# A change to a kernel

A Trainium2 kernel in raw Bass for eight cores. Each change is traced through the code before it is run; then its result is given, and at the end why.

## The inputs

From the reference program:

~~~python
kernel_name = 'mk_prb_d1_jaxref_2048_1448e3'
def setup_inputs(seed: int = 0):
    np.random.seed(seed)
    _w = jnp.asarray
    def _L0_attn_setup():
        import jax, jax.numpy as jnp
        import numpy as np
        B, T, D, S = (8, 4096, 2048, 64)
        key = jax.random.key(seed)
        ks = jax.random.split(key, 7)
        sd_in = 1.0 / np.sqrt(D)
        sd_s = 1.0 / np.sqrt(S)
        x = jax.random.normal(ks[0], (B, T, D), jnp.float32)
        Wa = jax.random.uniform(ks[1], (S, D), jnp.float32, -sd_in, sd_in)
        ba = jax.random.uniform(ks[2], (S,), jnp.float32, -sd_in, sd_in)
        Wb = jax.random.uniform(ks[3], (S, D), jnp.float32, -sd_in, sd_in)
        bb = jax.random.uniform(ks[4], (S,), jnp.float32, -sd_in, sd_in)
        Wout = jax.random.uniform(ks[5], (D, S), jnp.float32, -sd_s, sd_s)
        bout = jax.random.uniform(ks[6], (D,), jnp.float32, -sd_s, sd_s)
        return {'x': x, 'Wa': Wa, 'ba': ba, 'Wb': Wb, 'bb': bb, 'Wout': Wout, 'bout': bout}
    _L0_attn_in = _L0_attn_setup()
    def _L0_ffn_setup():
        import jax, jax.numpy as jnp
        import numpy as np
        B, S, D_IN, D_OUT = (4, 2048, 2048, 2048)
        EPS = 1e-10
        key = jax.random.key(seed)
        kx, kw, kb = jax.random.split(key, 3)
        x = jax.random.normal(kx, (B, S, D_IN), dtype=jnp.float32)
        weight = jax.random.normal(kw, (D_OUT, D_IN), dtype=jnp.float32) * 0.02
        bias = jax.random.normal(kb, (D_OUT,), dtype=jnp.float32) * 0.02
        return {'x': x, 'weight': weight, 'bias': bias}
    _L0_ffn_in = _L0_ffn_setup()
    _d = {
        "L0_attn_x": _L0_attn_in["x"],
        "L0_attn_Wa": _L0_attn_in["Wa"],
        "L0_attn_ba": _L0_attn_in["ba"],
        "L0_attn_Wb": _L0_attn_in["Wb"],
        "L0_attn_bb": _L0_attn_in["bb"],
        "L0_attn_Wout": _L0_attn_in["Wout"],
        "L0_attn_bout": _L0_attn_in["bout"],
        "L0_ffn_weight": _L0_ffn_in["weight"],
        "L0_ffn_bias": _L0_ffn_in["bias"],
    }
    _x0 = _d["L0_attn_x"]
    _d["L0_attn_x"] = jax.random.normal(jax.random.fold_in(jax.random.key(seed), 1), (8, 4096, 2048), dtype=_x0.dtype)
    del _x0
    return _d
~~~

## The kernel

This version passes the check below.

~~~python
import numpy as np
from contextlib import ExitStack
import concourse.bass as bass
import concourse.mybir as mybir
from concourse.bass_utils import run_bass_kernel_spmd
F32 = mybir.dt.float32
BF16 = mybir.dt.bfloat16
F16 = mybir.dt.float16
I32 = mybir.dt.int32
I16 = mybir.dt.int16
AF = mybir.ActivationFunctionType
OP = mybir.AluOpType
AX = mybir.AxisListType
T, D, S = 4096, 2048, 64
TT = 128
NT = T // TT
NCH = D // 128
NQ = 4
QW = D // NQ
NBANK = 6
NP = NT // 2
HD = D // 2
HC = NCH // 2
NSX = 6
MAGIC = 0x5F3759DF
INV_WN = 1.0 / (D * D)
EPS_W = 1e-10
EPS_LN = 1e-5
ABS_ACT = [c for c in range(NCH - 1) if c % 2 == 0]
ABS_DVE = [c for c in range(NCH - 1) if c % 2 == 1]
N_AA = len(ABS_ACT) + 2
N_AD = len(ABS_DVE) + 2
RND_DVE = [0, 4, 8, 12, 15]
RND_ACT = [c for c in range(NCH) if c not in RND_DVE]
PLAIN = ([(1, 2)] + [(0, q) for q in range(NQ)] + [(1, 0), (1, 1), (1, 3)]
         + [(2, q) for q in range(NQ)] + [(3, 2), (3, 3), (3, 0), (3, 1)])
NPL = len(PLAIN)
NFIRST = 7
PBANK = [6] + [i % NBANK for i in range(NPL - 1)]
SLOTS = [("X", "A11", "B11", None, 0, 0), ("Z", "A12", "B21", "ha0", 0, 0),
         ("X", "S2", "T2", None, 1, 0), ("Y", "S3", "T3", None, 1, 1),
         ("X", "S1", "T1", "hb1", 1, 1), ("Y", "A22", "T4", "hb0", 1, 0),
         ("X", "S4", "B22", "hd", 0, 1)]
NSL = 2 * len(SLOTS)
def unit_no(p, k):
    return NPL + NSL * (p - 2) + k + 1
def last_use(t):
    if t < 4:
        return 1 + max(i for i, (tt, _) in enumerate(PLAIN) if tt == t)
    return unit_no(t // 2, 3 if t % 2 == 0 else 11)
ORD = list(range(8)) + [t for n in range(4, NP) for t in (2 * n + 1, 2 * n)]
POS = {t: i for i, t in enumerate(ORD)}
TURNED = 6
def normed(t, half):
    return POS[t] + 1 if t < TURNED else TURNED + 2 * (POS[t] - TURNED) + half + 1
def build():
    nc = bass.Bass("TRN2", target_bir_lowering=False)
    x_d = nc.dram_tensor("x", [T, D], F32, kind="ExternalInput").ap()
    wt_d = nc.dram_tensor("wt", [D, D], F32, kind="ExternalInput").ap()
    wab_d = nc.dram_tensor("wab", [128, NCH * 128], F32, kind="ExternalInput").ap()
    bab_d = nc.dram_tensor("bab", [128, 1], F32, kind="ExternalInput").ap()
    wo_d = nc.dram_tensor("wo", [S, D], F32, kind="ExternalInput").ap()
    bo_d = nc.dram_tensor("bo", [1, D], F32, kind="ExternalInput").ap()
    bi_d = nc.dram_tensor("bi", [1, D], F32, kind="ExternalInput").ap()
    idn_d = nc.dram_tensor("idn", [128, 128], F16, kind="ExternalInput").ap()
    y_d = nc.dram_tensor("y", [T, D], F32, kind="ExternalOutput").ap()
    with ExitStack() as est:
        e = est.enter_context
        def sb(name, shape, dt):
            return e(nc.sbuf_tensor(name, shape, dt))
        def sem(name):
            return e(nc.semaphore(name))
        wbuf = sb("wbuf", [128, NCH * D], F32)
        wab = sb("wab_s", [128, NCH * 128], BF16)
        wocv = sb("wocv", [65, D], BF16)
        sx = sb("sx", [128, NSX * D], F32)
        xnT = sb("xnT", [128, 4 * D], F16)
        hA = sb("hA", [65, 4 * TT], BF16)
        hD = sb("hD", [128, 2 * TT], BF16)
        sa = sb("sa", [64, 2 * TT], F32)
        sb0 = sb("sb0", [64, 2 * TT], F32)
        hs = sb("hs", [64, 2 * TT], F32)
        h_in = sb("h_in", [64, 1], F32)
        bab = sb("bab_s", [128, 1], F32)
        sidn = sb("sidn", [128, 128], F16)
        ones = sb("ones", [128, 128], F32)
        acc = sb("acc", [128, N_AA + N_AD], F32)
        tot = sb("tot", [128, 1], F32)
        scl = sb("scl", [128, 1], F32)
        inv = sb("inv", [128, 1], F32)
        ninv = sb("ninv", [128, 1], F32)
        bst = sb("bst", [128, 2 * 24], F32)
        mv = sb("mv", [128, 4 * 2], F32)
        msq = sb("msq", [128, 2], F32)
        uu = sb("uu", [128, 2], F32)
        yr = sb("yr", [128, 4], F32)
        p1r = sb("p1r", [128, 4], F32)
        nmr = sb("nmr", [128, 4], F32)
        magic = sb("magic", [128, 2], I32)
        two_i = sb("two_i", [128, 2], I32)
        shi = sb("shi", [128, 2], I32)
        pu = e(nc.psum_tensor("pu", [128, NBANK * QW], F32))
        pt = e(nc.psum_tensor("pt", [128, QW], F32))
        pab = e(nc.psum_tensor("pab", [128, 512], F32))
        s_x = [sem(f"s_x{i}") for i in range(NSX)]
        s_st = [sem(f"s_st{i}") for i in range(NSX)]
        s_w = [sem(f"s_w{c}") for c in range(NCH)]
        s_wl = sem("s_wl")
        s_idn = sem("s_idn")
        s_bab = sem("s_bab")
        s_bo = sem("s_bo")
        s_bi = sem("s_bi")
        s_wabl = sem("s_wabl")
        s_wol = sem("s_wol")
        s_wo2 = sem("s_wo2")
        s_brow = sem("s_brow")
        s_ms = sem("s_ms")
        s_aa = sem("s_aa")
        s_ad = sem("s_ad")
        s_sum = sem("s_sum")
        s_inv = sem("s_inv")
        s_hrow = sem("s_hrow")
        s_rnd = sem("s_rnd")
        s_rnv = sem("s_rnv")
        s_tern = sem("s_tern")
        s_T = sem("s_T")
        s_S = sem("s_S")
        s_mv = sem("s_mv")
        s_stats = sem("s_stats")
        s_xnb = sem("s_xnb")
        s_tr = sem("s_tr")
        s_xnT = sem("s_xnT")
        s_dt = [sem(f"s_dt{h}") for h in range(2)]
        s_ab = sem("s_ab")
        s_tanh = sem("s_tanh")
        s_scan = sem("s_scan")
        s_hsb = sem("s_hsb")
        s_unit = sem("s_unit")
        s_ev = sem("s_ev")
        s_v = sem("s_v")
        block = e(nc.Block())
        ptr = pt[:, :].bitcast(F16)
        def wslot(c):
            return wbuf[:, c * D:(c + 1) * D]
        wh = wbuf[:, :].bitcast(F16)
        def wpart(c, lo, hi):
            return wh[:, 2 * D * c + lo:2 * D * c + hi]
        def wpair(c, lo, hi):
            return wh[:, 2 * D * c:2 * D * (c + 2)].rearrange(
                "p (c w) -> p c w", c=2)[:, :, lo:hi]
        wint = xnT[:, 3 * D:4 * D].bitcast(I16)
        wo2 = wpart(5, HD, D).bitcast(BF16)
        xnb = wpair(6, HD, D)
        def xs(t, lo=0, hi=D):
            return sx[:, (t % NSX) * D + lo:(t % NSX) * D + hi]
        def xT(t, lo=0, hi=D):
            return xnT[:, (t % 4) * D + lo:(t % 4) * D + hi]
        def bank(b):
            if b == NBANK:
                return pt[:, :]
            return pu[:, b * QW:(b + 1) * QW]
        def sfac(n, i):
            c = {1: 0, 2: 1, 3: 2, 4: 3 + n % 2}[i]
            return wpart(c, HD, D)
        def left(p, name, c):
            if name == "A11":
                return xT(2 * p, 128 * c, 128 * (c + 1))
            if name == "A12":
                return xT(2 * p, HD + 128 * c, HD + 128 * (c + 1))
            if name == "A22":
                return xT(2 * p + 1, HD + 128 * c, HD + 128 * (c + 1))
            return sfac(p, int(name[1]))[:, 128 * c:128 * (c + 1)]
        def right(name, c, h):
            slot, lo = {"B11": (0, 0), "B21": (HC, 0), "B22": (HC, HD),
                        "T1": (0, D), "T2": (0, D + HD),
                        "T3": (HC, D), "T4": (HC, D + HD)}[name]
            return wpart(slot + c, lo + h * QW, lo + (h + 1) * QW)
        def slot_bank(p, k):
            x0, z0 = (0, 4) if p % 2 == 0 else (4, 0)
            return {"X": x0, "Y": 2, "Z": z0}[SLOTS[k // 2][0]] + k % 2
        def target(p, k):
            _, _, _, _, tile, half = SLOTS[k // 2]
            return 2 * p + tile, half * HD + (k % 2) * QW
        @block.sync
        def _(sync):
            def load(t):
                if t >= NSX:
                    sync.wait_ge(s_st[t % NSX], 32 * (t // NSX))
                sync.dma_start(out=xs(t), in_=x_d[TT * t:TT * (t + 1), :]
                               ).then_inc(s_x[t % NSX], 16)
            def store(t, lo, hi, evicted, inc=16):
                sync.wait_ge(s_ev, evicted)
                sync.dma_start(out=y_d[TT * t:TT * (t + 1), lo:hi], in_=xs(t, lo, hi)
                               ).then_inc(s_st[t % NSX], 16)
            def turn(t):
                sync.wait_ge(s_unit, last_use(t - 4))
                for half in range(2):
                    sync.wait_ge(s_xnb, normed(t, half))
                    sync.dma_start_transpose(
                        out=xT(t, half * HD, (half + 1) * HD).rearrange(
                            "p (c w) -> p c w", c=HC),
                        in_=xnb[:, half, :]).then_inc(s_dt[half], 16)
            load(0)
            load(1)
            for c in range(NCH - 1):
                sync.dma_start(out=wslot(c),
                               in_=wt_d[128 * c:128 * (c + 1), :]
                               ).then_inc(s_w[c], 16)
            c = NCH - 1
            sync.dma_start(out=wbuf[:, c * D:c * D + HD],
                           in_=wt_d[128 * c:128 * (c + 1), 0:HD]).then_inc(s_w[c], 16)
            sync.dma_start(out=wbuf[:, c * D + HD:(c + 1) * D],
                           in_=wt_d[128 * c:128 * (c + 1), HD:D]).then_inc(s_wl, 16)
            load(2)
            load(3)
            sync.wait_ge(s_brow, 1)
            load(4)
            load(5)
            for t in range(4):
                store(t, 0, HD, last_use(t))
                store(t, HD, D, last_use(t))
                if t == 1:
                    load(6)
                    load(7)
                if t == 2:
                    turn(6)
            turn(7)
            for p in range(2, NP):
                m = p + 2
                a, b = 2 * p, 2 * p + 1
                if m < NP:
                    load(2 * m + 1)
                    load(2 * m)
                store(a, 0, HD, unit_no(p, 3))
                store(b, HD, D, unit_no(p, 9))
                if m < NP:
                    turn(2 * m + 1)
                store(b, 0, HD, unit_no(p, 11))
                if m < NP:
                    turn(2 * m)
                if p + 1 < NP:
                    store(a, HD, D, unit_no(p, 13))
                else:
                    store(a, HD, HD + QW, unit_no(p, 12))
                    store(a, HD + QW, D, unit_no(p, 13))
            for i in range(NSX):
                tiles = len(range(i, NT, NSX))
                more = 16 if i == (NT - 2) % NSX else 0
                sync.wait_ge(s_st[i], 32 * tiles + more)
        @block.scalar
        def _(scalar):
            scalar.dma_start(out=sidn[:, :], in_=idn_d[:, :]).then_inc(s_idn, 16)
            scalar.dma_start(out=bab[:, :], in_=bab_d[:, :]).then_inc(s_bab, 16)
            scalar.dma_start(out=xs(4)[64:65, :], in_=bo_d[:, :]).then_inc(s_bo, 16)
            scalar.dma_start(out=xs(5)[64:65, :], in_=bi_d[:, :]).then_inc(s_bi, 16)
            def norm(t):
                scalar.wait_ge(s_stats, POS[t] + 1 if t >= TURNED or t in (2, 3) else
                               t // 2 * 2 + 2)
                if t == 3:
                    scalar.wait_ge(s_tern, NCH + 1)
                elif 4 <= t < TURNED:
                    scalar.wait_ge(s_unit, last_use(t - 4))
                i = t % 4
                if t < TURNED:
                    scalar.activation(xT(t), xs(t), AF.Identity, bias=nmr[:, i:i + 1],
                                      scale=yr[:, i:i + 1]).then_inc(s_xnb, 1)
                    return
                if POS[t] == TURNED:
                    scalar.wait_ge(s_T, 8)
                    scalar.wait_ge(s_unit, 14)
                for half in range(2):
                    if POS[t] > TURNED:
                        scalar.wait_ge(s_dt[half], 16 * (POS[t] - TURNED))
                    scalar.activation(xnb[:, half, :], xs(t, half * HD, (half + 1) * HD),
                                      AF.Identity, bias=nmr[:, i:i + 1],
                                      scale=yr[:, i:i + 1]).then_inc(s_xnb, 1)
            def resid(t):
                scalar.wait_ge(s_xnb, normed(t, 1))
                i = t % 4
                scalar.activation(xs(t), xs(t), AF.Identity, bias=nmr[:, i:i + 1],
                                  scale=p1r[:, i:i + 1]).then_inc(s_v, 1)
            def evict_T(t, half):
                scalar.wait_ge(s_tr, 2 * POS[t] + half + 1)
                scalar.copy(xT(t, half * HD, (half + 1) * HD), ptr
                            ).then_inc(s_xnT, 1)
            def gates(n):
                scalar.wait_ge(s_ab, n + 1)
                if n >= 1:
                    scalar.wait_ge(s_scan, n)
                scalar.activation(sa[:, :], pab[0:64, 0:2 * TT], AF.Tanh,
                                  bias=bab[0:64, :])
                scalar.activation(sb0[:, :], pab[64:128, 0:2 * TT], AF.Tanh,
                                  bias=bab[64:128, :]).then_inc(s_tanh, 1)
            def states(n):
                scalar.wait_ge(s_scan, n + 1)
                if n >= 2:
                    scalar.wait_ge(s_unit, 8 * (n - 1) if n < 4 else
                                   unit_no(n - 2, NSL - 1))
                i = n % 2
                if n >= 2:
                    scalar.activation(hD[0:64, i * TT:(i + 1) * TT], hs[:, 0:TT],
                                      AF.Identity, bias=0.0, scale=inv[0:64, :])
                    scalar.activation(hD[64:128, i * TT:(i + 1) * TT], hs[:, TT:2 * TT],
                                      AF.Identity, bias=0.0, scale=ninv[0:64, :])
                scalar.activation(hA[0:64, 2 * i * TT:2 * (i + 1) * TT], hs[:, :],
                                  AF.Identity, bias=0.0, scale=inv[0:64, :]
                                  ).then_inc(s_hsb, 1)
            def absum(c, i, lo, hi):
                scalar.wait_ge(s_w[c], 16)
                if hi > HD and lo > 0:
                    scalar.wait_ge(s_wl, 16)
                if i >= 1:
                    scalar.wait_ge(s_aa, i)
                scalar.activation(pu[:, 0:hi - lo],
                                  wbuf[:, c * D + lo:c * D + hi], AF.Abs,
                                  accum_out=acc[:, i:i + 1]).then_inc(s_aa, 1)
            absum(0, 0, 0, D)
            norm(0)
            norm(1)
            absum(2, 1, 0, D)
            evict_T(0, 0)
            evict_T(0, 1)
            evict_T(1, 0)
            evict_T(1, 1)
            for i, c in enumerate(ABS_ACT):
                if i >= 2:
                    absum(c, i, 0, D)
                if i == 3:
                    resid(0)
                    resid(1)
            absum(NCH - 1, N_AA - 2, 0, QW)
            absum(NCH - 1, N_AA - 1, HD, HD + QW)
            scalar.wait_ge(s_inv, 1)
            scalar.wait_ge(s_bab, 16)
            for i, c in enumerate(RND_ACT):
                scalar.activation(wslot(c).bitcast(I16)[:, 0:D], wslot(c), AF.Identity,
                                  bias=0.0, scale=inv[:, :]).then_inc(s_rnd, 1)
                if i == 7:
                    gates(0)
            states(0)
            for n in range(1, NP):
                a, b = 2 * n, 2 * n + 1
                if n < TURNED // 2:
                    norm(a)
                    evict_T(a, 0)
                    norm(b)
                    evict_T(a, 1)
                    resid(a)
                    evict_T(b, 0)
                    evict_T(b, 1)
                    if n == 2:
                        norm(6)
                    resid(b)
                elif n > 3:
                    norm(a)
                    resid(a)
                gates(n)
                if n == 2:
                    norm(7)
                states(n)
                if n == 2:
                    resid(6)
                    resid(7)
                elif 3 <= n < NP - 1:
                    norm(b + 2)
                    resid(b + 2)
        @block.vector
        def _(vector):
            vector.memset(ones[:, :], 1.0)
            vector.memset(h_in[:, :], 0.0).then_inc(s_ms, 1)
            def stats(t):
                vector.wait_ge(s_x[t % NSX], 16 * (t // NSX + 1))
                lo = (t % 2) * 24
                for q in range(4):
                    vector.bn_stats(bst[:, lo + 6 * q:lo + 6 * q + 6],
                                    xs(t, 512 * q, 512 * (q + 1)))
                vector.drain()
                i = 2 * (t % 4)
                vector.bn_aggr(mv[:, i:i + 2], bst[:, lo:lo + 24]).then_inc(s_mv, 1)
            def scan(n):
                vector.wait_ge(s_tanh, n + 1)
                if n >= 1:
                    vector.wait_ge(s_hsb, n)
                vector.tensor_tensor_scan(hs[:, :], sa[:, :], sb0[:, :], h_in[:, 0:1],
                                          OP.mult, OP.add).then_inc(s_scan, 1)
                vector.drain()
                vector.tensor_copy(h_in[:, 0:1], hs[:, 2 * TT - 1:2 * TT])
            def add_to(out, b):
                vector.scalar_tensor_tensor(out, bank(b), scl[:, :], out,
                                            OP.mult, OP.add).then_inc(s_ev, 1)
            def plain(u):
                t, q = PLAIN[u]
                vector.wait_ge(s_v, POS[t] + 1)
                vector.wait_ge(s_unit, u + 1)
                add_to(xs(t, q * QW, (q + 1) * QW), PBANK[u])
            def take(p, k):
                t, lo = target(p, k)
                vector.wait_ge(s_v, POS[t] + 1)
                before = [j for j in range(k) if target(p, j) == (t, lo)]
                if before:
                    vector.wait_ge(s_ev, unit_no(p, before[-1]))
                vector.wait_ge(s_unit, unit_no(p, k))
                add_to(xs(t, lo, lo + QW), slot_bank(p, k))
            def absum(c, i, lo, hi):
                vector.wait_ge(s_w[c], 16)
                if hi > HD and lo > QW:
                    vector.wait_ge(s_wl, 16)
                vector.tensor_reduce(acc[:, N_AA + i:N_AA + i + 1],
                                     wbuf[:, c * D + lo:c * D + hi], axis=AX.X,
                                     op=OP.add, apply_absolute_value=True
                                     ).then_inc(s_ad, 1)
            def ternary(c):
                of = wint if c in RND_DVE else wslot(c).bitcast(I16)[:, 0:D]
                if c in RND_DVE:
                    vector.wait_ge(s_rnv, RND_DVE.index(c) + 2)
                else:
                    vector.wait_ge(s_rnd, RND_ACT.index(c) + 1)
                vector.tensor_scalar(wpart(c, 0, D), of, -1.0, 1.0,
                                     OP.max, OP.min).then_inc(s_tern, 1)
            def rounded(c):
                vector.wait_ge(s_tern, RND_DVE[RND_DVE.index(c) - 1] + 2)
                vector.tensor_scalar(wint, wslot(c), inv[:, :], None,
                                     OP.mult).then_inc(s_rnv, 1)
            def t1(c):
                vector.tensor_tensor(wpair(c, D, D + HD), wpair(c, HD, D),
                                     wpair(c, 0, HD), OP.subtract).then_inc(s_T, 1)
            def t3(c):
                vector.tensor_tensor(wpair(HC + c, D, D + HD), wpair(HC + c, HD, D),
                                     wpair(c, HD, D), OP.subtract).then_inc(s_T, 1)
            def t2(c):
                vector.tensor_tensor(wpair(c, D + HD, 2 * D), wpair(HC + c, D, D + HD),
                                     wpair(c, 0, HD), OP.add).then_inc(s_T, 1)
            def t4(c):
                vector.tensor_tensor(wpair(HC + c, D + HD, 2 * D), wpair(HC + c, 0, HD),
                                     wpair(c, D + HD, 2 * D), OP.subtract
                                     ).then_inc(s_T, 1)
            def s13(n):
                a, b = 2 * n, 2 * n + 1
                if n < TURNED // 2:
                    vector.wait_ge(s_xnT, 4 * n + 4)
                else:
                    for half in range(2):
                        vector.wait_ge(s_dt[half], 16 * (2 * n + 2 - TURNED))
                vector.tensor_tensor(sfac(n, 1), xT(b, 0, HD), xT(b, HD, D), OP.add
                                     ).then_inc(s_S, 1)
                vector.tensor_tensor(sfac(n, 3), xT(a, 0, HD), xT(b, 0, HD), OP.subtract
                                     ).then_inc(s_S, 1)
            def s2(n):
                vector.wait_ge(s_S, 4 * (n - 2) + 2)
                vector.tensor_tensor(sfac(n, 2), sfac(n, 1), xT(2 * n, 0, HD),
                                     OP.subtract).then_inc(s_S, 1)
            def s4(n):
                vector.wait_ge(s_S, 4 * (n - 2) + 3)
                vector.tensor_tensor(sfac(n, 4), xT(2 * n, HD, D), sfac(n, 2),
                                     OP.subtract).then_inc(s_S, 1)
            stats(0)
            stats(1)
            vector.wait_ge(s_bo, 16)
            vector.wait_ge(s_bi, 16)
            vector.tensor_tensor(wocv[64:65, :], xs(4)[64:65, :], xs(5)[64:65, :],
                                 OP.add).then_inc(s_brow, 1)
            for i, c in enumerate(ABS_DVE):
                absum(c, i, 0, D)
            absum(NCH - 1, N_AD - 2, QW, HD)
            absum(NCH - 1, N_AD - 1, HD + QW, D)
            vector.wait_ge(s_sum, 1)
            vector.reduce_sum(tot[:, :], pab[:, 256:256 + N_AA + N_AD], axis=AX.X)
            vector.drain()
            vector.tensor_scalar(scl[:, :], tot[:, :], INV_WN, EPS_W, OP.mult, OP.add)
            vector.drain()
            vector.reciprocal(inv[:, :], scl[:, :]).then_inc(s_inv, 1)
            vector.drain()
            for i, lo in enumerate((0, HD)):
                vector.tensor_scalar(wint[:, lo:lo + HD], wslot(0)[:, lo:lo + HD],
                                     inv[:, :], None, OP.mult).then_inc(s_rnv, 1)
                vector.wait_ge(s_rnv, i + 1)
                vector.tensor_scalar(wpart(0, lo, lo + HD), wint[:, lo:lo + HD],
                                     -1.0, 1.0, OP.max, OP.min).then_inc(s_tern, 1)
            for c in range(NCH):
                if c > 0:
                    ternary(c)
                if c == 5:
                    stats(2)
                elif c == 8:
                    stats(3)
                elif c == 13:
                    scan(0)
                elif c == 9:
                    vector.tensor_scalar(ninv[:, :], inv[:, :], -1.0, None, OP.mult
                                         ).then_inc(s_inv, 1)
                if c + 2 in RND_DVE:
                    rounded(c + 2)
            stats(4)
            stats(5)
            for u in range(NFIRST):
                plain(u)
            plain(7)
            for c in range(0, HC, 2):
                t1(c)
            scan(1)
            t3(0)
            t3(2)
            plain(8)
            plain(9)
            stats(ORD[6])
            t3(4)
            t3(6)
            plain(10)
            stats(ORD[7])
            plain(11)
            vector.wait_ge(s_T, 8)
            t2(0)
            t2(2)
            plain(12)
            plain(13)
            t2(4)
            t2(6)
            plain(14)
            s13(2)
            s2(2)
            s4(2)
            plain(15)
            scan(2)
            for p in range(2, NP):
                n, m = p + 1, p + 2
                take(p, 0)
                take(p, 1)
                if p == 2:
                    vector.wait_ge(s_T, 12)
                    t4(0)
                    t4(2)
                take(p, 2)
                take(p, 3)
                if p == 2:
                    t4(4)
                    t4(6)
                take(p, 4)
                take(p, 5)
                if m < NP:
                    stats(2 * m + 1)
                take(p, 6)
                take(p, 7)
                if m < NP:
                    stats(2 * m)
                take(p, 8)
                if n < NP:
                    scan(n)
                take(p, 9)
                if n < NP:
                    s13(n)
                take(p, 10)
                if n < NP:
                    s2(n)
                take(p, 11)
                if n < NP:
                    s4(n)
                take(p, 12)
                take(p, 13)
        @block.tensor
        def _(tensor):
            used = {}
            def turn(t, half):
                if half == 0:
                    tensor.wait_ge(s_xnb, POS[t] + 1)
                if POS[t] > 0 or half > 0:
                    tensor.wait_ge(s_xnT, 2 * POS[t] + half)
                if t == 2 and half == 0:
                    tensor.wait_ge(s_ev, 1)
                for c in range(8):
                    lo = half * HD + 128 * c
                    ins = tensor.transpose(ptr[:, 128 * c:128 * (c + 1)],
                                           xT(t, lo, lo + 128), sidn[:, :])
                ins.then_inc(s_tr, 1)
            def gate(n):
                if n < TURNED // 2:
                    tensor.wait_ge(s_xnT, 4 * n + 4)
                else:
                    for half in range(2):
                        tensor.wait_ge(s_dt[half], 16 * (2 * n + 2 - TURNED))
                if n >= 1:
                    tensor.wait_ge(s_tanh, n)
                two = xnT[:, (2 * n % 4) * D:(2 * n % 4 + 2) * D].rearrange(
                    "p (t w) -> p t w", t=2)
                for c in range(NCH):
                    ins = tensor.matmul(pab[:, 0:2 * TT], wab[:, 128 * c:128 * (c + 1)],
                                        two[:, :, 128 * c:128 * (c + 1)],
                                        start=(c == 0), stop=(c == NCH - 1))
                ins.then_inc(s_ab, 1)
            def plain_part(u, lo, hi):
                t, q = PLAIN[u]
                b = PBANK[u]
                if lo == 0:
                    if b in used:
                        tensor.wait_ge(s_ev, used[b])
                    used[b] = u + 1
                for c in range(lo, hi):
                    tensor.matmul(bank(b), xT(t, 128 * c, 128 * (c + 1)),
                                  wpart(c, q * QW, (q + 1) * QW), start=(c == 0),
                                  stop=False)
            def plain_mix(u):
                t, q = PLAIN[u]
                tensor.wait_ge(s_hsb, t // 2 + 1)
                tensor.matmul(bank(PBANK[u]), hA[:, (t % 4) * TT:(t % 4 + 1) * TT],
                              wocv[:, q * QW:(q + 1) * QW], start=False, stop=True
                              ).then_inc(s_unit, 1)
            def plain(u):
                plain_part(u, 0, NCH)
                plain_mix(u)
            def slot(p, k):
                _, lname, rname, state, _, _ = SLOTS[k // 2]
                b = slot_bank(p, k)
                h = k % 2
                tensor.wait_ge(s_ev, used[b])
                used[b] = unit_no(p, k)
                if p == 2 and rname[0] == "T":
                    tensor.wait_ge(s_T, {"1": 4, "3": 8, "2": 12, "4": 16}[rname[1]])
                if lname[0] == "S":
                    tensor.wait_ge(s_S, 4 * (p - 2) + {"1": 1, "3": 2, "2": 3, "4": 4
                                                       }[lname[1]])
                fresh = lname in ("A11", "A12", "S3")
                for c in range(HC):
                    ins = tensor.matmul(bank(b), left(p, lname, c), right(rname, c, h),
                                        start=(fresh and c == 0),
                                        stop=(state is None and c == HC - 1),
                                        skip_group_check=not fresh)
                i = p % 2
                if state is not None:
                    tensor.wait_ge(s_hsb, p + 1)
                if state == "ha0":
                    ins = tensor.matmul(bank(b), hA[:, 2 * i * TT:(2 * i + 1) * TT],
                                        wocv[:, h * QW:(h + 1) * QW],
                                        start=False, stop=True,
                                        skip_group_check=not fresh)
                elif state == "hb0":
                    ins = tensor.matmul(bank(b), hA[:, (2 * i + 1) * TT:2 * (i + 1) * TT],
                                        wocv[:, h * QW:(h + 1) * QW],
                                        start=False, stop=True,
                                        skip_group_check=not fresh)
                elif state == "hb1":
                    ins = tensor.matmul(bank(b), hA[:, (2 * i + 1) * TT:2 * (i + 1) * TT],
                                        wocv[:, HD + h * QW:HD + (h + 1) * QW],
                                        start=False, stop=True,
                                        skip_group_check=not fresh)
                elif state == "hd":
                    if p == 2:
                        tensor.wait_ge(s_wo2, 32)
                    ins = tensor.matmul(bank(b), hD[:, i * TT:(i + 1) * TT],
                                        wo2[:, h * QW:(h + 1) * QW],
                                        start=False, stop=True,
                                        skip_group_check=not fresh)
                ins.then_inc(s_unit, 1)
            tensor.wait_ge(s_idn, 16)
            turn(0, 0)
            turn(0, 1)
            turn(1, 0)
            turn(1, 1)
            def busy(n):
                for _ in range(n):
                    tensor.matmul(bank(5), xnT[:, 0:128], xnT[:, 0:QW], start=True,
                                  stop=True)
            tensor.wait_ge(s_ms, 1)
            tensor.wait_ge(s_xnT, 4)
            tensor.wait_ge(s_w[NCH - 2], 16)
            busy(5)
            tensor.wait_ge(s_w[NCH - 1], 16)
            busy(4)
            tensor.wait_ge(s_wl, 16)
            busy(2)
            tensor.wait_ge(s_aa, N_AA)
            tensor.wait_ge(s_ad, N_AD)
            tensor.matmul(pab[:, 256:256 + N_AA + N_AD], ones[:, :], acc[:, :],
                          start=True, stop=True).then_inc(s_sum, 1)
            busy(6)
            for c in range(NCH):
                if c == 0:
                    tensor.wait_ge(s_tern, 1)
                    for u in (1, 2, 5, 6):
                        plain_part(u, 0, 1)
                    tensor.wait_ge(s_tern, 2)
                    for u in (3, 4, 0):
                        plain_part(u, 0, 1)
                else:
                    tensor.wait_ge(s_tern, c + 2)
                    for u in range(NFIRST):
                        plain_part(u, c, c + 1)
                if c == 6:
                    tensor.wait_ge(s_wabl, 16)
                    gate(0)
            tensor.wait_ge(s_brow, 1)
            tensor.wait_ge(s_hrow, 1)
            tensor.wait_ge(s_wol, 16)
            for u in range(NFIRST):
                plain_mix(u)
            turn(2, 0)
            plain_part(7, 0, HC)
            turn(2, 1)
            plain_part(7, HC, NCH)
            plain_mix(7)
            turn(3, 0)
            plain_part(8, 0, HC)
            turn(3, 1)
            plain_part(8, HC, NCH)
            gate(1)
            plain_part(9, 0, NCH)
            plain_mix(8)
            plain_mix(9)
            plain(10)
            turn(4, 0)
            plain(11)
            turn(4, 1)
            plain(12)
            turn(5, 0)
            plain(13)
            turn(5, 1)
            plain(14)
            gate(2)
            plain(15)
            for p in range(2, NP):
                n = p + 1
                for k in range(NSL):
                    slot(p, k)
                    if n < NP and k == 6:
                        gate(n)
        @block.gpsimd
        def _(g):
            g.memset(magic[:, :], MAGIC)
            g.memset(two_i[:, :], 2)
            def chain(first, last):
                k = last - first + 1
                i = first % 4
                both = mv[:, 2 * i:2 * (i + k)].rearrange("p (t s) -> p s t", s=2)
                r = yr[:, i:i + k]
                u, m, h = uu[:, 0:k], msq[:, 0:k], shi[:, 0:k]
                g.wait_ge(s_mv, POS[last] + 1)
                if last >= 4:
                    g.wait_ge(s_xnb, normed(last - 4, 1))
                    g.wait_ge(s_v, POS[last - 4] + 1)
                g.drain()
                g.tensor_scalar(u, both[:, 1, :], EPS_LN, None, OP.add)
                g.drain()
                g.tensor_tensor(h, u.bitcast(I32), two_i[:, 0:k], OP.divide)
                g.drain()
                g.tensor_tensor(r.bitcast(I32), magic[:, 0:k], h, OP.subtract)
                g.tensor_scalar(u, u, -0.5, None, OP.mult)
                cols = [slice(c, c + 1) for c in range(k)]
                for _i in range(3):
                    g.drain()
                    for c in cols:
                        g.tensor_scalar(m[:, c], r[:, c], r[:, c], u[:, c],
                                        OP.mult, OP.mult)
                    g.drain()
                    for c in cols:
                        g.tensor_scalar(r[:, c], m[:, c], 1.5, r[:, c],
                                        OP.add, OP.mult)
                g.drain()
                for c in cols:
                    g.tensor_scalar(nmr[:, i + c.start:i + c.stop], both[:, 0, c], -1.0,
                                    r[:, c], OP.mult, OP.mult)
                g.tensor_scalar(p1r[:, i:i + k], r, 1.0, None, OP.add)
                g.drain().then_inc(s_stats, k)
            chain(0, 1)
            g.wait_ge(s_wl, 16)
            g.dma_start(out=wab[:, :], in_=wab_d[:, :]).then_inc(s_wabl, 16)
            g.dma_start(out=wocv[0:64, :], in_=wo_d[:, :]).then_inc(s_wol, 16)
            g.wait_ge(s_inv, 1)
            for i in range(4):
                g.tensor_scalar(hA[64:65, i * TT:(i + 1) * TT], ones[64:65, :],
                                inv[64:65, :], None, OP.mult)
            g.drain().then_inc(s_hrow, 1)
            chain(2, 2)
            chain(3, 3)
            chain(4, 5)
            for t in ORD[TURNED:TURNED + 2]:
                chain(t, t)
            g.wait_ge(s_unit, 14)
            g.wait_ge(s_T, 8)
            g.dma_start(out=wo2[0:64, :], in_=wo_d[:, HD:D]).then_inc(s_wo2, 16)
            g.dma_start(out=wo2[64:128, :], in_=wo_d[:, HD:D]).then_inc(s_wo2, 16)
            for t in ORD[TURNED + 2:]:
                chain(t, t)
    return nc
_CACHE = {}
def kernel(L0_attn_x, L0_attn_Wa, L0_attn_ba, L0_attn_Wb, L0_attn_bb,
           L0_attn_Wout, L0_attn_bout, L0_ffn_weight, L0_ffn_bias):
    f32 = np.float32
    x = np.ascontiguousarray(np.asarray(L0_attn_x, dtype=f32))
    wab = np.concatenate([np.asarray(L0_attn_Wa, dtype=f32),
                          np.asarray(L0_attn_Wb, dtype=f32)], axis=0)
    wab = np.ascontiguousarray(wab.reshape(128, NCH, 128).transpose(2, 1, 0)
                               ).reshape(128, NCH * 128)
    bab = np.concatenate([np.asarray(L0_attn_ba, dtype=f32),
                          np.asarray(L0_attn_bb, dtype=f32)]).reshape(128, 1)
    wo = np.ascontiguousarray(np.asarray(L0_attn_Wout, dtype=f32).T)
    bo = np.asarray(L0_attn_bout, dtype=f32).reshape(1, D)
    wt = np.ascontiguousarray(np.asarray(L0_ffn_weight, dtype=f32).T)
    bi = np.asarray(L0_ffn_bias, dtype=f32).reshape(1, D)
    if "nc" not in _CACHE:
        _CACHE["nc"] = build()
    nc = _CACHE["nc"]
    idn = np.eye(128, dtype=f32).astype(np.float16)
    shared = dict(wab=wab, bab=bab, wo=wo, bo=bo, bi=bi, wt=wt, idn=idn)
    in_maps = [dict(shared, x=np.ascontiguousarray(x[b])) for b in range(8)]
    res = run_bass_kernel_spmd(nc, in_maps, core_ids=list(range(8)))
    out = np.stack([np.asarray(res.results[b]["y"]) for b in range(8)], axis=0)
    return out.astype(np.float32, copy=False)
~~~

## The check

Each version is built for the chip and then run in the instruction-level simulator with its race detector on. The run must end, and the outputs must be finite and agree with the reference within bounds. A version can fail by a data race, a semaphore race, a deadlock, NaN or inf, wrong values, a read of memory that it has not written, or a refusal by the build. The simulator fills memory that was never written with NaN and refuses most reads of bytes that still belong to an earlier tile. The race detector takes semaphore waits and drains, with what follows from them, as order. Queue order serves between TensorE's matmuls and transposes, except in the row-tile case below; on another engine it does not order a compute instruction's write after an earlier compute instruction's read, whatever the distance. It also counts as data races, when nothing orders them, two engines on one PSUM bank and 32-partition quadrant, reads included; two matmuls from different row tiles of one tiling mode into one bank and quadrant; and two Pool instructions in which different Q7 cores both read or both write the same 16 partitions, the cores being counted from each operand's start partition. A wait on an engine's compute instruction covers its earlier compute instructions. Most reads of SBUF or PSUM bytes last written under another tensor's name are refused, padding included.

## Change 1, to the kernel above

~~~diff
--- before.py
+++ after.py
@@ -32,6 +32,8 @@
 N_AD = len(ABS_DVE) + 2
 RND_DVE = [0, 4, 8, 12, 15]
 RND_ACT = [c for c in range(NCH) if c not in RND_DVE]
+PIECES = [(0, QW), (QW, HD), (HD, D)]
+NPC = len(PIECES)
 PLAIN = ([(1, 2)] + [(0, q) for q in range(NQ)] + [(1, 0), (1, 1), (1, 3)]
          + [(2, q) for q in range(NQ)] + [(3, 2), (3, 3), (3, 0), (3, 1)])
 NPL = len(PLAIN)
@@ -84,8 +86,7 @@
         bab = sb("bab_s", [128, 1], F32)
         sidn = sb("sidn", [128, 128], F16)
         ones = sb("ones", [128, 128], F32)
-        acc = sb("acc", [128, N_AA + N_AD], F32)
-        tot = sb("tot", [128, 1], F32)
+        acc = sb("acc", [128, N_AA + N_AD + 1], F32)
         scl = sb("scl", [128, 1], F32)
         inv = sb("inv", [128, 1], F32)
         ninv = sb("ninv", [128, 1], F32)
@@ -178,6 +179,9 @@
         def slot_bank(p, k):
             x0, z0 = (0, 4) if p % 2 == 0 else (4, 0)
             return {"X": x0, "Y": 2, "Z": z0}[SLOTS[k // 2][0]] + k % 2
+        def tail(p, k):
+            return p == NP - 1 and k == NSL - 1
+        TAILB = slot_bank(NP - 1, NSL - 3)
         def target(p, k):
             _, _, _, _, tile, half = SLOTS[k // 2]
             return 2 * p + tile, half * HD + (k % 2) * QW
@@ -242,10 +246,11 @@
                     store(a, HD, D, unit_no(p, 13))
                 else:
                     store(a, HD, HD + QW, unit_no(p, 12))
-                    store(a, HD + QW, D, unit_no(p, 13))
+                    store(a, HD + QW, HD + QW + QW // 2, unit_no(p, 13))
+                    store(a, HD + QW + QW // 2, D, unit_no(p, 13) + 1)
             for i in range(NSX):
                 tiles = len(range(i, NT, NSX))
-                more = 16 if i == (NT - 2) % NSX else 0
+                more = 32 if i == (NT - 2) % NSX else 0
                 sync.wait_ge(s_st[i], 32 * tiles + more)
         @block.scalar
         def _(scalar):
@@ -257,7 +262,7 @@
                 scalar.wait_ge(s_stats, POS[t] + 1 if t >= TURNED or t in (2, 3) else
                                t // 2 * 2 + 2)
                 if t == 3:
-                    scalar.wait_ge(s_tern, NCH + 1)
+                    scalar.wait_ge(s_tern, NCH + NPC - 1)
                 elif 4 <= t < TURNED:
                     scalar.wait_ge(s_unit, last_use(t - 4))
                 i = t % 4
@@ -345,8 +350,8 @@
                     evict_T(a, 0)
                     norm(b)
                     evict_T(a, 1)
+                    evict_T(b, 0)
                     resid(a)
-                    evict_T(b, 0)
                     evict_T(b, 1)
                     if n == 2:
                         norm(6)
@@ -366,7 +371,8 @@
                     resid(b + 2)
         @block.vector
         def _(vector):
-            vector.memset(ones[:, :], 1.0)
+            vector.memset(ones[:, :], INV_WN)
+            vector.memset(acc[:, N_AA + N_AD:], EPS_W / INV_WN / 128)
             vector.memset(h_in[:, :], 0.0).then_inc(s_ms, 1)
             def stats(t):
                 vector.wait_ge(s_x[t % NSX], 16 * (t // NSX + 1))
@@ -399,8 +405,19 @@
                 before = [j for j in range(k) if target(p, j) == (t, lo)]
                 if before:
                     vector.wait_ge(s_ev, unit_no(p, before[-1]))
+                b = slot_bank(p, k)
+                if tail(p, k):
+                    vector.wait_ge(s_unit, unit_no(p, k))
+                    add_to(xs(t, lo, lo + QW), b)
+                    vector.wait_ge(s_ev, unit_no(p, k))
+                    vector.wait_ge(s_unit, unit_no(p, k) + 1)
+                    out = xs(t, lo + QW // 2, lo + QW)
+                    vector.scalar_tensor_tensor(
+                        out, bank(TAILB)[:, QW // 2:QW], scl[:, :], out,
+                        OP.mult, OP.add).then_inc(s_ev, 1)
+                    return
                 vector.wait_ge(s_unit, unit_no(p, k))
-                add_to(xs(t, lo, lo + QW), slot_bank(p, k))
+                add_to(xs(t, lo, lo + QW), b)
             def absum(c, i, lo, hi):
                 vector.wait_ge(s_w[c], 16)
                 if hi > HD and lo > QW:
@@ -412,13 +429,13 @@
             def ternary(c):
                 of = wint if c in RND_DVE else wslot(c).bitcast(I16)[:, 0:D]
                 if c in RND_DVE:
-                    vector.wait_ge(s_rnv, RND_DVE.index(c) + 2)
+                    vector.wait_ge(s_rnv, RND_DVE.index(c) + NPC)
                 else:
                     vector.wait_ge(s_rnd, RND_ACT.index(c) + 1)
                 vector.tensor_scalar(wpart(c, 0, D), of, -1.0, 1.0,
                                      OP.max, OP.min).then_inc(s_tern, 1)
             def rounded(c):
-                vector.wait_ge(s_tern, RND_DVE[RND_DVE.index(c) - 1] + 2)
+                vector.wait_ge(s_tern, RND_DVE[RND_DVE.index(c) - 1] + NPC)
                 vector.tensor_scalar(wint, wslot(c), inv[:, :], None,
                                      OP.mult).then_inc(s_rnv, 1)
             def t1(c):
@@ -464,17 +481,15 @@
             absum(NCH - 1, N_AD - 2, QW, HD)
             absum(NCH - 1, N_AD - 1, HD + QW, D)
             vector.wait_ge(s_sum, 1)
-            vector.reduce_sum(tot[:, :], pab[:, 256:256 + N_AA + N_AD], axis=AX.X)
-            vector.drain()
-            vector.tensor_scalar(scl[:, :], tot[:, :], INV_WN, EPS_W, OP.mult, OP.add)
+            vector.reduce_sum(scl[:, :], pab[:, 256:256 + N_AA + N_AD + 1], axis=AX.X)
             vector.drain()
             vector.reciprocal(inv[:, :], scl[:, :]).then_inc(s_inv, 1)
             vector.drain()
-            for i, lo in enumerate((0, HD)):
-                vector.tensor_scalar(wint[:, lo:lo + HD], wslot(0)[:, lo:lo + HD],
+            for i, (lo, hi) in enumerate(PIECES):
+                vector.tensor_scalar(wint[:, lo:hi], wslot(0)[:, lo:hi],
                                      inv[:, :], None, OP.mult).then_inc(s_rnv, 1)
                 vector.wait_ge(s_rnv, i + 1)
-                vector.tensor_scalar(wpart(0, lo, lo + HD), wint[:, lo:lo + HD],
+                vector.tensor_scalar(wpart(0, lo, hi), wint[:, lo:hi],
                                      -1.0, 1.0, OP.max, OP.min).then_inc(s_tern, 1)
             for c in range(NCH):
                 if c > 0:
@@ -491,8 +506,10 @@
                 if c + 2 in RND_DVE:
                     rounded(c + 2)
             stats(4)
+            for u in range(3):
+                plain(u)
             stats(5)
-            for u in range(NFIRST):
+            for u in range(3, NFIRST):
                 plain(u)
             plain(7)
             for c in range(0, HC, 2):
@@ -618,12 +635,27 @@
                     tensor.wait_ge(s_S, 4 * (p - 2) + {"1": 1, "3": 2, "2": 3, "4": 4
                                                        }[lname[1]])
                 fresh = lname in ("A11", "A12", "S3")
+                i = p % 2
+                if tail(p, k):
+                    tensor.wait_ge(s_hsb, p + 1)
+                    tensor.wait_ge(s_ev, used[TAILB])
+                    for lo, b in ((0, b), (QW // 2, TAILB)):
+                        hi = lo + QW // 2
+                        for c in range(HC):
+                            tensor.matmul(bank(b)[:, lo:hi], left(p, lname, c),
+                                          right(rname, c, h)[:, lo:hi],
+                                          start=(b == TAILB and c == 0), stop=False,
+                                          skip_group_check=True)
+                        tensor.matmul(bank(b)[:, lo:hi], hD[:, i * TT:(i + 1) * TT],
+                                      wo2[:, h * QW + lo:h * QW + hi], start=False,
+                                      stop=True, skip_group_check=True
+                                      ).then_inc(s_unit, 1)
+                    return
                 for c in range(HC):
                     ins = tensor.matmul(bank(b), left(p, lname, c), right(rname, c, h),
                                         start=(fresh and c == 0),
                                         stop=(state is None and c == HC - 1),
                                         skip_group_check=not fresh)
-                i = p % 2
                 if state is not None:
                     tensor.wait_ge(s_hsb, p + 1)
                 if state == "ha0":
@@ -668,28 +700,33 @@
             busy(2)
             tensor.wait_ge(s_aa, N_AA)
             tensor.wait_ge(s_ad, N_AD)
-            tensor.matmul(pab[:, 256:256 + N_AA + N_AD], ones[:, :], acc[:, :],
+            tensor.matmul(pab[:, 256:256 + N_AA + N_AD + 1], ones[:, :], acc[:, :],
                           start=True, stop=True).then_inc(s_sum, 1)
             busy(6)
             for c in range(NCH):
                 if c == 0:
                     tensor.wait_ge(s_tern, 1)
-                    for u in (1, 2, 5, 6):
+                    for u in (1, 5):
                         plain_part(u, 0, 1)
                     tensor.wait_ge(s_tern, 2)
+                    for u in (2, 6):
+                        plain_part(u, 0, 1)
+                    tensor.wait_ge(s_tern, 3)
                     for u in (3, 4, 0):
                         plain_part(u, 0, 1)
                 else:
-                    tensor.wait_ge(s_tern, c + 2)
+                    tensor.wait_ge(s_tern, c + NPC)
                     for u in range(NFIRST):
                         plain_part(u, c, c + 1)
+                        if c == NCH - 1 and u == 0:
+                            tensor.wait_ge(s_brow, 1)
+                            tensor.wait_ge(s_hrow, 1)
+                            tensor.wait_ge(s_wol, 16)
+                            plain_mix(0)
                 if c == 6:
                     tensor.wait_ge(s_wabl, 16)
                     gate(0)
-            tensor.wait_ge(s_brow, 1)
-            tensor.wait_ge(s_hrow, 1)
-            tensor.wait_ge(s_wol, 16)
-            for u in range(NFIRST):
+            for u in range(1, NFIRST):
                 plain_mix(u)
             turn(2, 0)
             plain_part(7, 0, HC)
@@ -765,7 +802,7 @@
             g.wait_ge(s_inv, 1)
             for i in range(4):
                 g.tensor_scalar(hA[64:65, i * TT:(i + 1) * TT], ones[64:65, :],
-                                inv[64:65, :], None, OP.mult)
+                                inv[64:65, :], 1.0 / INV_WN, OP.mult, OP.mult)
             g.drain().then_inc(s_hrow, 1)
             chain(2, 2)
             chain(3, 3)
~~~

### Trace

1. Hunks in order.
- `PIECES` and `NPC` = 3: (0,512), (512,1024), (1024,2048).
- `acc` gains one column (20 in all); `tot` is removed.
- `tail(p, k)` holds only for p=15, k=13; `TAILB` = `slot_bank(15, 11)`.
- The last store is split in two, and `more` becomes 32.
- `norm(3)` waits `s_tern` NCH+NPC-1 = 18.
- `evict_T(b, 0)` moves ahead of `resid(a)`.
- `ones` holds `INV_WN`; the new `acc` column holds `EPS_W / INV_WN / 128`.
- `take` gains a tail branch with two adds.
- `s_rnv`/`s_tern` thresholds use `NPC`; `scl` comes straight from `reduce_sum`; wslot(0) is rounded in three pieces.
- `plain(0..2)` moves ahead of `stats(5)`.
- `slot` gains a tail branch over banks 5 and 3.
- The sum matmul has 20 columns; the c=0 schedule has three waits; `plain_mix(0)` moves into c=15.
- The `hA` ones row is multiplied by `1.0 / INV_WN`.

2. Scale arithmetic. N_AA = 8+2 = 10 and N_AD = 7+2 = 9, so the new column is index 19, and pab columns 256..275 are written and read. INV_WN = 2^-22 is a power of two. The column contributes 128 × EPS_W/(INV_WN·128) × INV_WN = EPS_W, so the reduced sum equals the old `tot*INV_WN + EPS_W`. The memset of column 19 precedes the `h_in` memset that increments `s_ms`; TensorE executes `tensor.wait_ge(s_ms, 1)`, so the column is ordered before the matmul. No accumulator output touches column 19.

3. Readers of the changed `ones`: the sum matmul and the Pool row write; `busy` uses `xnT`. The row is INV_WN × inv × 2^22 = inv, unchanged. Pool waits `s_inv` 1, which covers the memset. One pointer scalar with one immediate is a form already used in `chain`'s nmr line, so operand shape is not an issue. `scl` is followed by `vector.drain()` before `reciprocal`, which closes the removed step's read-after-write.

4. Pieces of wslot(0), in bytes. Piece 0 reads fp32 bytes 0–2047 and writes fp16 0–1023. Piece 1 reads 2048–4095 and writes 1024–2047, inside piece 0's read range. Piece 2 reads 4096–8191 and writes 2048–4095, piece 1's read range. Could a write overtake the read? `vector.wait_ge(s_rnv, i + 1)` stands before each fp16 write, so that piece's read and all earlier ones have completed. The `wint` ranges of the three pieces are disjoint.

5. Counts. After c=0, `s_rnv` = 3 and `s_tern` = 3. `rounded(4)` waits `s_tern` 0+3 = 3 and makes `s_rnv` 4; `ternary(4)` waits 1+3 = 4. `rounded(8)` waits 4+3 = 7, which is what `ternary(4)` brings. `ternary(15)` waits 4+3 = 7, the fifth rounding's value. Final `s_tern` = 3+15 = 18, matching `norm(3)`, which overwrites `wint`'s slot. The counts agree.

6. TensorE at c=0. PLAIN: u1=(0,0), u5=(1,0) read columns 0–511 after `s_tern` 1; u2, u6 have q=1 (piece 1) after 2; u3=(0,2), u4=(0,3), u0=(1,2) lie in piece 2 after 3. Later c waits c+3, matching `ternary(c)`. Banks 6,0..5 are distinct, so each start clears only its own bank.

7. Does the early `plain_mix(0)` make a cycle? It needs `s_hsb` 1, from `states(0)`, which needs `scan(0)` at VectorE c=13, which needs `gates(0)`, which needs `gate(0)` at TensorE c=6, earlier in its queue. `s_brow`, `s_hrow` and `s_wol` depend on nothing later on TensorE. `s_unit` still counts unit 0 first, then 1..6. VectorE reads bank 6 while TensorE writes 0..5: different banks, and `turn(2, 0)` still waits `s_ev` 1.

8. `plain(0..2)` before `stats(5)`. These need `s_v` 2 (`resid(0)`, `resid(1)`, both in ScalarE's abs loop) and `s_unit` 3; neither needs `stats(5)`. `chain(4, 5)` waits `s_mv` 6, and its consumer `norm(4)` follows all of n=1 on ScalarE. Does anything in n=1 need `stats(5)` before VectorE reaches it? n=1 needs `s_ev` values from `plain`, then `scan(1)` after `stats(5)`; VectorE waits there only on tensor units 1–3, already reachable. `stats(5)` rewriting the `bst` half of `stats(3)` still has `stats(4)`'s drain between.

9. The ScalarE swap. At n=1, `evict_T(3, 0)` waits `s_tr` 7 from `turn(3, 0)`, reached after `plain_mix(7)`. That needs bank 0 free (`s_ev` 2) and `s_hsb` 1, not `resid(2)`. `turn(3, 0)` needs `s_xnb` 4 and `s_xnT` 6, both ahead of the swapped pair. At n=2, `turn(5, 0)` follows `plain(11)` and `plain(12)`: banks 4 and 5, `s_ev` 6 and 7, from `plain(5)` and `plain(6)`, tile 1 only; `s_hsb` 2 comes from `states(1)`. `resid(4)` is not in that chain. `resid` order, hence `s_v` meaning, is unchanged.

10. The tail on TensorE. b = 4+1 = 5 and TAILB = 2+1 = 3. Columns 0–255 go to bank 5 with start False, adding to the X partial sum, whose written bits stand. Columns 256–511 go to bank 3 with start True at c=0. Is X's partial lost for those columns? VectorE first adds all 512 columns of bank 5, in which 256–511 still hold X's partial, then adds bank 3's half; the sum is complete. `start=(b == TAILB and c == 0)` uses the loop's b, and the tuple was built with b=5 beforehand. The `wo2` slices are 512+lo..512+hi, in range.

11. Bank conflicts there. `tensor.wait_ge(s_ev, used[TAILB])` is unit_no(15,11), so VectorE has read bank 3. The older wait on used[5] (unit 9) still precedes. While VectorE reads bank 5, TensorE writes bank 3; the Trainium skill's PSUM page makes collisions per bank and quadrant, so different banks are clean. VectorE's bank 3 read waits `s_unit` unit_no+1, incremented by the last matmul. Does that upper-half add see the first add? `vector.wait_ge(s_ev, unit_no(p, k))` orders it.

12. Final stores. Columns 1536–1791 leave after `s_ev` unit_no(15,13), while VectorE writes 1792–2047, disjoint. The second store waits one more, which the second add supplies. Slot 0 holds six tiles: 5×32 + 64 = 224 = 32·6 + 32.

13. Weighing: no step leaves a fault. The riskiest new access is bank 3's reuse for the last half-slot, closed by `tensor.wait_ge(s_ev, used[TAILB])` and by the full-width bank 5 add. The forecast is that the version passes.

Verdict before the run: it passes the check (chance of passing: 93 in 100).

### Result

The version passed the check. It also gave the right result on a Trainium2 chip.

## Why change 1 passed

A near version failed with a data race:

~~~text
PsumBankConflict: PSUM bank conflict (core 0): DVE READ(pu) and the earlier PE WRITE(pu) both use PSUM bank 5, partitions 0-31, and nothing orders them: the earlier instruction is PE instruction #2331 and engine DVE is only synchronized with PE instructions through #2322.
Prior Instruction I-4921 :  PE Matmult out=[dt.float32@pu_set+2816:[[3072, 128], [1, 256]]] in=[dt.bfloat16@wbuf_set+22272:[[65536, 128], [1, 256]], dt.bfloat16@hD_set+128:[[256, 128], [1, 128]]] start_tensor_calc=False stop_tensor_calc=True tile_size=(128, 128) tile_position=(0, 0)  update:S[s_unit]++1
[cut]
~~~

From that version to this one:

~~~diff
--- before.py
+++ after.py
@@ -182,4 +182,5 @@
         def tail(p, k):
             return p == NP - 1 and k == NSL - 1
+        TAILB = slot_bank(NP - 1, NSL - 3)
         def target(p, k):
             _, _, _, _, tile, half = SLOTS[k // 2]
@@ -407,10 +408,12 @@
                 b = slot_bank(p, k)
                 if tail(p, k):
-                    for i in range(2):
-                        vector.wait_ge(s_unit, unit_no(p, k) + i)
-                        out = xs(t, lo + i * QW // 2, lo + (i + 1) * QW // 2)
-                        vector.scalar_tensor_tensor(
-                            out, bank(b)[:, i * QW // 2:(i + 1) * QW // 2], scl[:, :],
-                            out, OP.mult, OP.add).then_inc(s_ev, 1)
+                    vector.wait_ge(s_unit, unit_no(p, k))
+                    add_to(xs(t, lo, lo + QW), b)
+                    vector.wait_ge(s_ev, unit_no(p, k))
+                    vector.wait_ge(s_unit, unit_no(p, k) + 1)
+                    out = xs(t, lo + QW // 2, lo + QW)
+                    vector.scalar_tensor_tensor(
+                        out, bank(TAILB)[:, QW // 2:QW], scl[:, :], out,
+                        OP.mult, OP.add).then_inc(s_ev, 1)
                     return
                 vector.wait_ge(s_unit, unit_no(p, k))
@@ -635,10 +638,13 @@
                 i = p % 2
                 if tail(p, k):
-                    for lo in (0, QW // 2):
+                    tensor.wait_ge(s_hsb, p + 1)
+                    tensor.wait_ge(s_ev, used[TAILB])
+                    for lo, b in ((0, b), (QW // 2, TAILB)):
                         hi = lo + QW // 2
                         for c in range(HC):
                             tensor.matmul(bank(b)[:, lo:hi], left(p, lname, c),
-                                          right(rname, c, h)[:, lo:hi], start=False,
-                                          stop=False, skip_group_check=True)
+                                          right(rname, c, h)[:, lo:hi],
+                                          start=(b == TAILB and c == 0), stop=False,
+                                          skip_group_check=True)
                         tensor.matmul(bank(b)[:, lo:hi], hD[:, i * TT:(i + 1) * TT],
                                       wo2[:, h * QW + lo:h * QW + hi], start=False,
~~~

The easiest place to break is the last unit, `tail(p, k)` at p=15, k=13, now computed in two column halves so that VectorE can start on the first while TensorE computes the second.

The near version's VectorE code used `bank(b)` for both halves, and its TensorE code looped `for lo in (0, QW // 2)` into the same `bank(b)`. Nothing then kept TensorE from writing columns 256–511 of bank 5 (`pu_set+2816` = 5·512 + 256) while VectorE read it. Its message says VectorE is ordered only through PE #2322 while the conflicting write is #2331. The difference of nine is one half: eight `c` matmuls plus the `hD` one. So the read is the first half's add, although the message does not print the VectorE instruction: the second half's add waits for the `s_unit` count that #2331 itself brings.

The deciding rule, stated by the check and by the Trainium skill's PSUM page, is that two engines collide by bank and 32-partition quadrant, disjoint columns included.

Here `for lo, b in ((0, b), (QW // 2, TAILB))` sends the second half to bank 3. `tensor.wait_ge(s_ev, used[TAILB])` makes sure bank 3 has been read first. `add_to(xs(t, lo, lo + QW), b)` still takes bank 5 full width, so the old partial in its upper columns is not lost; bank 3's half is added after `unit_no(p, k) + 1`.

The trace in hindsight. Steps 10 and 11 decided it, for the right cause: banks 5 and 3, the full-width add, and the wait on `used[TAILB]`.

One step is worded falsely. Step 8, on `scan(1)`: "VectorE waits there only on tensor units 1–3". Units 1–3 are what stands before `stats(5)`; `scan(1)` also sits behind `plain(3)` to `plain(7)`, so `s_unit` must reach 8, and `plain` waits on `s_v` 2 as well. No cycle follows: unit 8 needs `s_ev` 2 and `s_hsb` 1 and, through `turn(2, 0)` and `turn(2, 1)` ahead of it in the queue, `s_xnb` 3 and `s_xnT` 5, none of which needs `stats(5)`. In step 11, "unit 9" is loose for k=9, whose count is `unit_no(15, 9)` = 208.

The pass settles, for the simulator, the doubts over `NPC` thresholds, the early `plain_mix(0)`, the `evict_T(b, 0)` swap and the final store counts. The chip run gave the right result. No step rested on left-out lines.

To carry over. When a PSUM result is split so that VectorE reads one part while TensorE computes the next, check that the parts lie in different banks (or quadrants), that the borrowed bank has been read out first, and that a partial left in the old bank is still added.
